# A change to a kernel

A Trainium2 kernel in raw Bass. Each change is traced through the code before it is run; then its result is given, and at the end why.

## The inputs

From the reference program:

~~~python
kernel_name = 'mk_adj_resnorm_d2_adj_r2_8b7bb7'
~~~

The reference program's inputs, by name, type and shape:

~~~text
x: float32 [4096, 128]
adj: float32 [4096, 4096]
L0_gnn_x2: float32 [4096, 128]
L0_gnn_eps1: float32 [1]
L0_gnn_eps2: float32 [1]
L0_gnn_W1: float32 [3, 128, 128]
L0_gnn_b1: float32 [3, 128]
L0_gnn_W2: float32 [3, 128, 128]
L0_gnn_b2: float32 [3, 128]
L0_gnn_Wm: float32 [128, 256]
L0_gnn_bm: float32 [128]
L1_gnn_W_in1: float32 [128, 256]
L1_gnn_b_in1: float32 [256]
L1_gnn_W_out1: float32 [256, 256]
L1_gnn_b_out1: float32 [256]
L1_gnn_W_self1: float32 [128, 256]
L1_gnn_b_self1: float32 [256]
L1_gnn_g1: float32 [256]
L1_gnn_be1: float32 [256]
L1_gnn_W_in2: float32 [256, 128]
L1_gnn_b_in2: float32 [128]
L1_gnn_W_out2: float32 [128, 128]
L1_gnn_b_out2: float32 [128]
L1_gnn_W_self2: float32 [256, 128]
L1_gnn_b_self2: float32 [128]
L1_gnn_g2: float32 [128]
L1_gnn_be2: float32 [128]
~~~

## The kernel

This version passes the check below. Parts that the changes do not touch are left out, as marked.

~~~python
import numpy as np
import concourse.bass as bass
from concourse import mybir
from contextlib import ExitStack
N = 4096
D = 128
DH = 256
LAYERS = 3
TN = N // D
CH = 512
NCH = N // CH
TPC = CH // D
KT = 2
G = TN // KT
XT = 2 * TN // 8
TILES = NCH * G
LOAD = KT * CH
NRAW = 8
NSPLIT = 4
LOOK = 2
THRESH = 1e-06
EPS = 1e-08
LN_EPS = 1e-05
SMALL = 2 * THRESH * N
SUM_LIMIT = 1.5 * N
def gnn_kernel(nc, adj_rows, adj_cols, x_in, x2_in, mlp_w, merge_w, win1_t, wout1, wself1,
               win2_t, wout2, wself2, cols_in, rows_in, eps_in, ident_in, r_dram, out):
    f32, f32r, i32 = mybir.dt.float32, mybir.dt.float32r, mybir.dt.int32
    ALU, ACT, AX = mybir.AluOpType, mybir.ActivationFunctionType, mybir.AxisListType
    ds = bass.ds
    ctx = ExitStack()
    with ctx:
        def sb(name, shape, dt=f32):
            return ctx.enter_context(nc.sbuf_tensor(name, shape, dt))
        def sem(name):
            return ctx.enter_context(nc.semaphore(name))
# ... lines 37 to 47 left out
        w_self1 = sb("w_self1", [128, DH])
        w_c1 = sb("w_c1", [128, DH])
# ... lines 50 to 59 left out
        b_out1 = bias_rows[:, 7 * D:7 * D + DH]
        b_self1 = bias_rows[:, 7 * D + DH:7 * D + 2 * DH]
        bc1_row = sb("bc1_row", [128, DH])
        col_rep = sb("col_rep", [128, 3, 128])
        scale = sb("scale", [128, 2])
        ident = sb("ident", [128, 128])
        ident_r = sb("ident_r", [128, 128], f32r)
        rows01 = sb("rows01", [128, 128], f32r)
        add1 = sb("add1", [128, DH], f32r)
        add2 = sb("add2", [128, DH], f32r)
        part0 = sb("part0", [128, 2])
        ones = sb("ones", [128, 128])
        ln_eps = sb("ln_eps", [128, 1])
        wk = sb("wk", [128, 8, CH])
        axA, axB, m1A, m1B = wk[:, 0, :], wk[:, 1, :], wk[:, 2, :], wk[:, 3, :]
        res0, y0 = wk[:, 4, :], wk[:, 5, :]
        ut, u_n, u_t, h_t = wk[:, 0, :], wk[:, 1, :], wk[:, 2, :], wk[:, 3, :]
        h_n = wk[:, 4, :]
        y1 = wk[:, 5:7, :].rearrange("p a (b n) -> p (a b) n", b=2)
        wk_sum = wk[:, 7, :]
        h2t = sb("h2t", [128, 2, CH])
        z2 = h2t[:, 0, :]
        z3 = h2t[:, 1, :]
        stats = sb("stats", [128, TPC, 6])
        mv = sb("mv", [128, TPC, 2])
        std = sb("std", [128, TPC])
        rstd = sb("rstd", [128, TPC])
        shift = sb("shift", [128, TPC])
        nd = sb("nd", [128, 4, TN])
# ... lines 89 to 96 left out
        qe = sb("qe", [128, TN])
        ne = sb("ne", [128, TN])
        beta = sb("beta", [128, TN])
# ... lines 100 to 102 left out
        big = ctx.enter_context(nc.psum_tensor("big", [128, 4 * CH], f32))
        sm = ctx.enter_context(nc.psum_tensor("sm", [128, 4, CH], f32))
        pair = big[:, 2 * CH:4 * CH].rearrange("p (t n) -> p t n", n=DH)
# ... lines 106 to 109 left out
        biases = sem("biases")
# ... lines 111 to 117 left out
        agg_out = sem("agg_out")
# ... lines 119 to 130 left out
        flag_ps = sem("flag_ps")
        flag_v = sem("flag_v")
        r_rows_sb = sem("r_rows_sb")
        r_stored = sem("r_stored")
        rb_in = sem("rb_in")
        wsum_in = sem("wsum_in")
        wsum_ps = sem("wsum_ps")
        node_v = sem("node_v")
        u_ps = sem("u_ps")
        u_scaled_v = sem("u_scaled_v")
        ht_ps = sem("ht_ps")
        u_scaled = sem("u_scaled")
        u_sb = sem("u_sb")
        ut_ps = sem("ut_ps")
        ut_sb = sem("ut_sb")
        hn_sb = sem("hn_sb")
        o1_ps = sem("o1_ps")
        var1 = sem("var1")
        std1 = sem("std1")
        rstd2 = sem("rstd2")
        z2_sb = sem("z2_sb")
# ... lines 152 to 164 left out
        passed = sem("passed")
        out_done = sem("out_done")
        class Chain:
            def __init__(self, eng, s, per_chunk, c):
                self.eng, self.sem, self.k, self.c, self.n = eng, s, per_chunk, c, 0
            def step(self, ins):
                self.n += 1
                ins.then_inc(self.sem, 1)
            def wait(self):
                wait_ge(self.eng, self.sem, self.c * self.k + self.n)
        def wait_ge(eng, s, value):
            assert not isinstance(value, int) or value > 0
            eng.wait_ge(s, value)
        A_STD, A_H2, A_G2 = (10, 11), (13, 14), (15, 16)
        V_Y1, V_NORM, V_LO = (8, 9), (11, 12), (15, 16)
        P_OUT, P_Z, P_G2 = (5, 6), (9, 10), (11, 13)
        A_G2, V_LO = (15, 15), (15, 15)
        V0, V1, V2 = 5, 6, 8
        def tile(p, c, g):
            return c * G + (p * TILES + g)
        def at(p, c, g):
            if p == 0 and isinstance(c, int):
                return tile(p, c, g) + 2 * (g // 4 + 1)
            return tile(p, c, g) + XT
        def aggregated(eng, p, c):
            wait_ge(eng, used, c * G + (p * TILES + G))
        def slot_of(p, c, g):
            return (at(p, c, g) if p == 0 and isinstance(c, int) else g) % NRAW
        def uses(p, c, g):
            return at(p, c, g) // NRAW + 1 if isinstance(c, int) \
                else c * (G // NRAW) + ((XT + p * TILES + g) // NRAW + 1)
        FEATURES = [(part, b, 6 * part + b) for part in range(XT // 2) for b in range(2)]
        def tile_of(mem, g, n, f=LOAD):
            return mem[:, g % n, 0:f]
        block = ctx.enter_context(nc.Block())
        def sweep(eng, body):
            body(0)
            with eng.Fori(1, NCH) as c:
                body(c)
        @block.sync
        def _(sp):
            def load_features(g):
                for part, b, n in FEATURES:
                    if 4 * part == g:
                        if n >= NRAW:
                            sp.wait_ge(lo_done, n - NRAW + 1)
                        sp.dma_start(raw[:, n % NRAW, :], (x_in, x2_in)[b][:, part * LOAD:(part + 1) * LOAD])\
                          .then_inc(raw_in[n % NRAW], 16)
            for p in range(3):
                def loads(c, p=p):
                    for g in range(G):
                        first = p == 0 and isinstance(c, int)
                        if first:
                            load_features(g)
                        if not (first and at(p, c, g) < NRAW):
                            wait_ge(sp, lo_done, at(p, c, g) - NRAW + 1)
                        src = (adj_rows if p == 0 else adj_cols)[ds(c * G + g, 1)]
                        s = slot_of(p, c, g)
                        sp.dma_start(raw[:, s, :], src.rearrange("a p n -> p (a n)")).then_inc(raw_in[s], 16)
                sweep(sp, loads)
            sp.wait_ge(out_done, 16 * NCH + 16)
        @block.gpsimd
        def _(pool):
# ... lines 228 to 230 left out
            def load_row(n):
                src = r_dram[ds((n % NCH) * TPC, TPC), :].rearrange("t n -> (t n)")
                pool.dma_start(rb[:, ds((n % 2) * CH, CH)], src.partition_broadcast(128)).then_inc(rb_in, 16)
# ... lines 234 to 236 left out
            with pool.Fori(2, 2 * NCH) as n:
                wait_ge(pool, rb_in, n * 16)
                wait_ge(pool, lo_done, n * G + at(1, -1, 0))
                load_row(n)
            pool.wait_ge(rb_in, 16 * 2 * NCH)
        @block.scalar
        def _(act):
            for dst, src in ((mlp[:, :, :], mlp_w), (merge[:, :, :], merge_w), (w_self1[:, :], wself1),
# ... lines 245 to 248 left out
                             (axA[:, 0:DH], win1_t), (m1A, wout1), (y0[:, 0:D], wout2)):
                act.dma_start(dst, src).then_inc(w_in, 16)
            def split_features(g):
                for part, b, n in FEATURES:
                    if 4 * part == g:
                        act.wait_ge(raw_in[n % NRAW], 16 * (n // NRAW + 1))
                        nc.scalar.activation(xs_hi[:, b, part * LOAD:(part + 1) * LOAD], raw[:, n % NRAW, :],
                                             ACT.Copy).then_inc(hi_done, 1)
            def copy_products():
                act.wait_ge(setup, 1)
                act.wait_ge(prod_ps, 1)
                nc.scalar.copy(w_c1[:, :], sm[:, 0, 0:DH])
                nc.scalar.copy(bc1_row[:, :], sm[:, 1, 0:DH])
                nc.scalar.copy(w_2[:, :, 0, :], sm[:, 2, 0:2 * D].rearrange("p (a n) -> p a n", a=2))
                nc.scalar.copy(out2_rows[:, 0:D], sm[:, 3, 0:D]).then_inc(prod_sb, 1)
            def split(p, c, g):
                if p == 0 and isinstance(c, int):
                    split_features(g)
                wait_ge(act, raw_in[slot_of(p, c, g)], 16 * uses(p, c, g))
                if p:
                    wait_ge(act, masked, c * G + ((p - 1) * TILES + g + 1))
                if not (p == 0 and isinstance(c, int) and g < NSPLIT):
                    wait_ge(act, used, tile(p, c, g) - NSPLIT + 1)
                dst = hi[:, g % NSPLIT, :]
                src = raw[:, slot_of(p, c, g), :]
                if p:
                    nc.scalar.activation(dst, src, ACT.Copy).then_inc(hi_done, 1)
                    return
                for k in range(KT):
                    last = nc.scalar.activation(dst[:, k * CH:(k + 1) * CH], src[:, k * CH:(k + 1) * CH], ACT.Copy,
                                                accum_out=s_part[:, ds(c + (g * KT + k) * NCH, 1)])
                last.then_inc(hi_done, 1)
            def normalise(dst, y, width):
                for t in range(TPC):
                    cols = slice(t * width, (t + 1) * width)
                    last = nc.scalar.activation(dst[:, cols], y[:, cols], ACT.Identity, scale=rstd[:, t:t + 1],
                                                bias=shift[:, t:t + 1])
                return last
            def scale_nodes(c, tiles=TPC):
                for t in range(tiles):
                    last = nc.scalar.activation(u_n[:, t * D:(t + 1) * D], sm[:, 0, t * D:(t + 1) * D], ACT.Copy,
                                                scale=qe[:, ds(c * TPC + t, 1)])
                last.then_inc(u_scaled, 1)
            def finish0(g, c):
                if g == 2:
                    aggregated(act, 0, c)
                    bank = (c % 2) * CH
                    nc.scalar.activation(axA, big[:, ds(bank, CH)], ACT.Copy, scale=scale[:, 0:1])
                    nc.scalar.activation(axB, big[:, ds(bank + 2 * CH, CH)], ACT.Copy,
                                         scale=scale[:, 1:2]).then_inc(agg_out, 1)
                if g in (4, 6, 8):
                    layer = (g - 4) // 2
                    wait_ge(act, mlp_ps, c * LAYERS + layer + 1)
                    dst = ((m1A, m1B), (axA, axB))[layer % 2]
                    for b in range(2):
                        last = nc.scalar.activation(dst[b], sm[:, b, :], ACT.Relu,
                                                    bias=bias_cols[:, b * LAYERS + layer:b * LAYERS + layer + 1])
                    last.then_inc(mlp_sb, 1)
                if g == 12:
                    wait_ge(act, var0, c + 1)
                    nc.scalar.activation(std[:, :], mv[:, :, 1], ACT.Sqrt, bias=ln_eps[:, :]).then_inc(std0, 1)
                if g == 13:
                    wait_ge(act, h_nat, c + 1)
                    nc.scalar.activation(h_hi[:, ds(c * CH, CH)], y0, ACT.Copy).then_inc(h_hi_done, 1)
            def finish1(g, c):
                if g == 3:
                    aggregated(act, 1, c)
                    nc.scalar.activation(ut, big[:, ds((c % 2) * CH, CH)], ACT.Copy).then_inc(agg_out, 1)
                if g == 4:
                    wait_ge(act, ht_ps, c + 1)
                    nc.scalar.activation(h_t, sm[:, 2, :], ACT.Copy)
                if g == 5:
                    wait_ge(act, u_ps, c + 1)
                    wait_ge(act, node_v, c + 1)
                    scale_nodes(c, 2)
                if g == 7:
                    wait_ge(act, ut_ps, c + 1)
                    nc.scalar.activation(u_t, sm[:, 1, :], ACT.Copy).then_inc(ut_sb, 1)
                if g in A_STD:
                    half = A_STD.index(g)
                    wait_ge(act, var1, c * 2 + half + 1)
                    nc.scalar.activation(std[:, 2 * half:2 * half + 2], mv[:, 2 * half:2 * half + 2, 1], ACT.Sqrt,
                                         bias=ln_eps[:, :]).then_inc(std1, 1)
                if g in A_H2:
                    half = A_H2.index(g)
                    wait_ge(act, z_ps, c * 2 + half + 1)
                    cols = slice(half * DH, (half + 1) * DH)
                    for b in range(2):
                        last = nc.scalar.activation(h2t[:, b, cols], sm[:, half, b * DH:(b + 1) * DH], ACT.Relu,
                                                    scale=bias_cols[:, 6 + b:7 + b], bias=bias_cols[:, 8 + b:9 + b])
                    last.then_inc(h2_sb, 1)
                for half in (h for h in range(2) if A_G2[h] == g):
                    wait_ge(act, g2_ps, c * 2 + half + 1)
                    g2 = sm[:, 2 + half, :].rearrange("p (b m n) -> p b m n", b=2, m=2)
                    for m, dst in enumerate((t_hi, own_hi)):
                        last = nc.scalar.activation(dst[:, ds(c * CH + half * DH, DH)].rearrange("p (t n) -> p t n", n=D),
                                                    g2[:, :, m, :], ACT.Copy)
                    last.then_inc(g2_sb, 1)
            def finish2(g, c):
                if g == 3:
                    aggregated(act, 2, c)
                    nc.scalar.activation(ut, big[:, ds((c % 2) * CH, CH)], ACT.Copy).then_inc(agg_out, 1)
                if g == 5:
                    wait_ge(act, t_ps, c + 1)
                    scale_nodes(c)
                if g in (8, 12):
                    k = (g - 8) // 4
                    wait_ge(act, var2, c * 2 + k + 1)
                    nc.scalar.activation(std[:, :], mv[:, :, 1], ACT.Sqrt, bias=ln_eps[:, :]).then_inc(std2, 1)
                if g == 9:
                    wait_ge(act, rstd2, c + 1)
                    normalise(z2, u_n, D).then_inc(z2_sb, 1)
                if g == 13:
                    wait_ge(act, out_sb, c + 1)
                    act.dma_start(out[ds(c, 1)].rearrange("a p n -> p (a n)"), z3).then_inc(out_done, 16)
            finish = (finish0, finish1, finish2)
            for p in range(3):
                def chunk(c, p=p):
                    first = isinstance(c, int)
                    for g in range(G):
                        split(p, c, g)
                        if first and p == 0 and g == 9:
                            copy_products()
                        if first and p:
                            finish[p - 1](g, NCH - 1)
                        elif not first:
                            finish[p](g, c - 1)
# ... lines 376 to 379 left out
        def _(dve):
            def set_up():
                dve.sem_inc(out_done, 16)
                nc.vector.memset(ones[:, :], 1.0).then_inc(biases, 1)
                nc.vector.memset(w_acc[:, :], 0.0)
                nc.vector.memset(ln_eps[:, :], LN_EPS)
                dve.wait_ge(w_in, 16 * 12)
                dve.wait_ge(biases, 1)
                nc.vector.tensor_scalar(scale[:, :], scale[:, :], 1.0, 1.0, ALU.add, ALU.add)
                nc.vector.tensor_tensor(b_out1, b_out1, b_self1, ALU.add)
# ... lines 390 to 400 left out
            def split_features(g):
                for part, b, n in FEATURES:
                    if 4 * part == g:
                        cols = slice(part * LOAD, (part + 1) * LOAD)
                        dve.wait_ge(hi_done, n + 1)
                        nc.vector.tensor_tensor(xs_lo[:, b, cols], raw[:, n % NRAW, :], xs_hi[:, b, cols].bitcast(f32),
                                                ALU.subtract).then_inc(lo_done, 1)
            def split(p, c, g):
                first = p == 0 and isinstance(c, int)
                s = slot_of(p, c, g)
                src, low = raw[:, s, :], lo[:, g % NSPLIT, :]
                if first:
                    split_features(g)
                if p == 0:
                    wait_ge(dve, raw_in[s], 16 * uses(p, c, g))
                    if not (first and g < NSPLIT):
                        wait_ge(dve, used, tile(p, c, g) - NSPLIT + 1)
                    nc.vector.scalar_tensor_tensor(low, src, SMALL, src, ALU.is_le, ALU.logical_and,
                                                   accum_out=small_n[:, ds(c * G + g, 1)]).then_inc(count_done, 1)
                    wait_ge(dve, count_done, c * G + g + 1)
                wait_ge(dve, hi_done, at(p, c, g) + 1)
                nc.vector.tensor_tensor(low, src, hi[:, g % NSPLIT, :].bitcast(f32), ALU.subtract)\
                    .then_inc(lo_done, 1)
            def mask(p, c, g, flag):
                n = c * G + ((p - 1) * TILES + g)
                src = raw[:, g % NRAW, :]
                with dve.If(flag == 1):
# ... lines 428 to 439 left out
                    else:
# ... lines 441 to 451 left out
                        wait_ge(dve, gen, before + 3)
                        nc.vector.tensor_tensor(acc, acc, parts[1], ALU.add).then_inc(masked, 1)
                with dve.Else():
                    dve.sem_inc(masked, 1)
            def layer_norm_stats(chain, y, width, ready, tiles=range(TPC)):
                chain.wait()
                for t in tiles:
                    last = nc.vector.bn_stats(stats[:, t, :], y[:, t * width:(t + 1) * width])
                chain.step(last)
                chain.wait()
                dve.sem_inc(passed, 1)
                for t in tiles:
                    last = nc.vector.bn_aggr(mv[:, t, :], stats[:, t, :])
                last.then_inc(ready, 1)
            def normalise(chain, dst, y, width, tiles=slice(0, TPC)):
                chain.step(nc.vector.reciprocal(rstd[:, tiles], std[:, tiles]))
                chain.wait()
                for t in range(tiles.start, tiles.stop):
                    cols = slice(t * width, (t + 1) * width)
                    last = nc.vector.tensor_scalar(dst[:, cols], y[:, cols], mv[:, t, 0:1], rstd[:, t:t + 1],
                                                   ALU.subtract, ALU.mult)
                return last
            chains = {}
            def factor_and_shift(chain):
                chain.step(nc.vector.reciprocal(rstd[:, :], std[:, :]))
                chain.wait()
                return nc.vector.scalar_tensor_tensor(shift[:, :], mv[:, :, 0], -1.0, rstd[:, :], ALU.mult, ALU.mult)
            def row4(row):
                return row.rearrange("p (a n) -> p a n", a=1).broadcast_to([128, TPC, row.shape[-1]])
            def t4(x):
                return x.rearrange("p (t n) -> p t n", t=TPC)
            def finish0(g, c):
                if g == 6:
                    k = chains[0] = Chain(dve, v0, V0, c)
                    k.step(nc.vector.tensor_tensor(res0, xs_hi[:, 0, ds(c * CH, CH)].bitcast(f32),
                                                   xs_lo[:, 0, ds(c * CH, CH)].bitcast(f32), ALU.add))
                    k.wait()
                    k.step(nc.vector.tensor_tensor(t4(res0), t4(res0), row4(bm_row), ALU.add))
                k = chains.get(0)
                if g == 10:
                    wait_ge(dve, merged, c + 1)
                    k.wait()
                    k.step(nc.vector.tensor_tensor(y0, sm[:, 2, :], res0, ALU.add))
                if g == 11:
# ... lines 496 to 504 left out
            def node_factors(wsum, r, nodes, steps, before):
                rec, has, q, width = nd[:, 1], nd[:, 2], nd[:, 3], wsum.shape[-1]
                rec, has, q = (x[:, 0:width] for x in (rec, has, q))
                nc.vector.tensor_scalar(rec, wsum, EPS, None, ALU.add).then_inc(steps, 1)
                wait_ge(dve, steps, before + 1)
                nc.vector.tensor_scalar(has, wsum, 0.0, None, ALU.is_gt)
                nc.vector.reciprocal(rec, rec).then_inc(steps, 1)
                wait_ge(dve, steps, before + 2)
                nc.vector.tensor_tensor(q, rec, r, ALU.mult)
                nc.vector.tensor_tensor(rec, wsum, rec, ALU.mult)
                nc.vector.tensor_scalar(ne[:, nodes], has, -1.0, 1.0, ALU.mult, ALU.add).then_inc(steps, 1)
                wait_ge(dve, steps, before + 3)
                nc.vector.tensor_tensor(qe[:, nodes], q, has, ALU.mult)
                nc.vector.tensor_tensor(beta[:, nodes], rec, ne[:, nodes], ALU.add).then_inc(steps, 1)
                wait_ge(dve, steps, before + 4)
            def finish1(g, c, flag):
                if g == 0:
                    chains[0] = Chain(dve, v1, V1, c)
                    with dve.If(flag == 1):
                        wait_ge(dve, masked, (c + 1) * G)
                        nc.vector.tensor_copy(wk_sum, w_acc[:, ds((c % 2) * CH, CH)]).then_inc(wsum_in, 1)
                    with dve.Else():
                        dve.sem_inc(wsum_in, 1)
                    nc.vector.tensor_tensor(h_n, h_hi[:, ds(c * CH, CH)].bitcast(f32),
                                            h_lo[:, ds(c * CH, CH)].bitcast(f32), ALU.add).then_inc(hn_sb, 1)
                k = chains.get(0)
                if g == 3:
                    with dve.If(flag == 1):
                        wait_ge(dve, wsum_ps, c + 1)
                        nc.vector.tensor_copy(nd[:, 0, 0:TPC], sm[:, 3, 0:TPC]).then_inc(node_steps, 1)
                        wait_ge(dve, node_steps, c * 5 + 5)
                        node_factors(nd[:, 0, 0:TPC], ones[:, 0:TPC], ds(c * TPC, TPC), node_steps, c * 5 + 5)
                        nc.vector.tensor_copy(nd[:, 0, 0:1], ones[:, 0:1]).then_inc(node_v, 1)
                    with dve.Else():
                        dve.sem_inc(node_v, 1)
                if g == 5:
                    wait_ge(dve, u_ps, c + 1)
                    wait_ge(dve, u_scaled, c + 1)
                    for t in range(2, TPC):
                        last = nc.vector.tensor_scalar(u_n[:, t * D:(t + 1) * D], sm[:, 0, t * D:(t + 1) * D],
                                                       qe[:, ds(c * TPC + t, 1)], None, ALU.mult)
                    last.then_inc(u_scaled_v, 1)
                if g == 6:
                    with dve.If(flag == 1):
                        wait_ge(dve, u_scaled_v, c + 1)
                        for t in range(TPC):
                            cols = slice(t * D, (t + 1) * D)
                            last = nc.vector.scalar_tensor_tensor(u_n[:, cols], h_n[:, cols], ne[:, ds(c * TPC + t, 1)],
                                                                  u_n[:, cols], ALU.mult, ALU.add)
                        last.then_inc(u_sb, 1)
                    with dve.Else():
                        dve.sem_inc(u_sb, 1)
                if g in V_Y1:
                    half = V_Y1.index(g)
                    wait_ge(dve, o1_ps, c * 2 + half + 1)
                    tiles = range(2 * half, 2 * half + 2)
                    for t in tiles:
                        last = nc.vector.scalar_tensor_tensor(y1[:, t, :], bc1_row[:, :], beta[:, ds(c * TPC + t, 1)],
                                                              pair[:, t, :], ALU.mult, ALU.add)
                    k.step(last)
                    layer_norm_stats(k, y1.rearrange("p t n -> p (t n)"), DH, var1, tiles)
                if g in V_NORM:
                    half = V_NORM.index(g)
                    wait_ge(dve, std1, c * 2 + half + 1)
                    flat = y1.rearrange("p t n -> p (t n)")
                    normalise(k, flat, flat, DH, slice(2 * half, 2 * half + 2)).then_inc(z_sb, 1)
                if g == 15:
                    assert k.n == V1, k.n
                    for half in range(2):
                        wait_ge(dve, g2_sb, c * 2 + half + 1)
                        g2 = sm[:, 2 + half, :].rearrange("p (b m n) -> p b m n", b=2, m=2)
                        for m, (up, low) in enumerate(((t_hi, t_lo), (own_hi, own_lo))):
                            cols = ds(c * CH + half * DH, DH)
                            last = nc.vector.tensor_tensor(low[:, cols].rearrange("p (t n) -> p t n", n=D), g2[:, :, m, :],
                                                           up[:, cols].bitcast(f32).rearrange("p (t n) -> p t n", n=D),
                                                           ALU.subtract)
                    last.then_inc(t_lo_done, 1)
            def finish2(g, c, flag):
                if g == 6:
                    k = chains[0] = Chain(dve, v2, V2, c)
                    with dve.If(flag == 1):
                        wait_ge(dve, u_scaled, c + (NCH + 1))
                        for n, part in enumerate((t_hi, t_lo)):
                            for t in range(TPC):
                                cols = slice(t * D, (t + 1) * D)
                                last = nc.vector.scalar_tensor_tensor(
                                    u_n[:, cols], part[:, ds(c * CH + t * D, D)].bitcast(f32),
                                    ne[:, ds(c * TPC + t, 1)], u_n[:, cols], ALU.mult, ALU.add)
                            last.then_inc(own_steps, 1)
                            wait_ge(dve, own_steps, c * 2 + n + 1)
                        nc.vector.tensor_copy(nd[:, 0, 0:1], ones[:, 0:1])
                    with dve.Else():
                        dve.sem_inc(passed, 1)
                    wait_ge(dve, u_scaled, c + (NCH + 1))
                    wait_ge(dve, y2_ps, c + 1)
                    k.step(nc.vector.tensor_tensor(u_n, sm[:, 1, :], u_n, ALU.add))
                k = chains.get(0)
                if g == 7:
                    layer_norm_stats(k, u_n, D, var2)
                if g == 8:
                    wait_ge(dve, std2, c * 2 + 1)
                    factor_and_shift(k).then_inc(rstd2, 1)
                if g == 10:
                    wait_ge(dve, z2_sb, c + 1)
                    k.step(nc.vector.tensor_tensor(t4(z2), t4(z2), row4(g2_row), ALU.mult))
                    k.wait()
                    k.step(nc.vector.tensor_tensor(t4(z2), t4(z2), row4(be2_row), ALU.add))
                if g == 11:
                    k.wait()
                    k.step(nc.vector.scalar_tensor_tensor(z2, z2, 0.0, sm[:, 2, :], ALU.max, ALU.add))
                    layer_norm_stats(k, z2, D, var2)
                if g == 12:
                    wait_ge(dve, std2, c * 2 + 2)
                    wait_ge(dve, out_done, c * 16 + 16)
                    normalise(k, z3, z2, D).then_inc(out_sb, 1)
                    assert k.n == V2, k.n
            def lay_out_biases():
                dve.wait_ge(prod_sb, 1)
                for n, (dst, row) in enumerate(((add1, b_out1), (add2, out2_rows))):
                    high, low = wk[:, 4, 0:DH], wk[:, 4, DH:2 * DH]
                    nc.vector.tensor_copy(dst[:, :], row).then_inc(biases, 1)
                    dve.wait_ge(biases, 4 * n + 2)
                    nc.vector.tensor_tensor(low, row, dst[:, :].bitcast(f32), ALU.subtract).then_inc(biases, 1)
                    dve.wait_ge(biases, 4 * n + 3)
                    nc.vector.tensor_scalar(low, low, part0[:, 1:2], None, ALU.mult).then_inc(biases, 1)
                    dve.wait_ge(biases, 4 * n + 4)
                    nc.vector.scalar_tensor_tensor(dst[:, :], dst[:, :].bitcast(f32), part0[:, 0:1], low,
                                                   ALU.mult, ALU.add).then_inc(biases, 1)
                dve.wait_ge(biases, 9)
            def chunk0(c):
                for g in range(G):
                    split(0, c, g)
                    if isinstance(c, int) and g == 4:
                        set_up()
                    if isinstance(c, int) and g == 12:
                        lay_out_biases()
                    if not isinstance(c, int):
                        finish0(g, c - 1)
# ... lines 643 to 645 left out
            nc.vector.tensor_reduce(s_all[:, :], s_part[:, :].rearrange("p (k c) -> p k c", c=NCH),
                                    axis=AX.X, op=ALU.add).then_inc(totals, 1)
            dve.wait_ge(totals, 1)
            nc.vector.tensor_scalar(over[:, 0:TN], s_all[:, :], SUM_LIMIT, None, ALU.is_ge)
            nc.vector.tensor_scalar(over[:, TN:2 * TN], s_all[:, :], 0.0, None, ALU.is_le)
            nc.vector.tensor_scalar(r_all[:, :], s_all[:, :], EPS, None, ALU.add).then_inc(totals, 1)
            dve.wait_ge(totals, 2)
            nc.vector.reciprocal(r_all[:, :], r_all[:, :])
            nc.vector.tensor_reduce(small_n[:, TILES:TILES + 1], over[:, :], axis=AX.X, op=ALU.add)\
                .then_inc(totals, 1)
            dve.wait_ge(totals, 3)
            nc.vector.tensor_reduce(bad[:, 0:1], small_n[:, :], axis=AX.X, op=ALU.add).then_inc(totals, 1)
            dve.wait_ge(flag_ps, 1)
            nc.vector.tensor_scalar(flag_i[:, :], sm[:, 3, 0:1], 0.0, None, ALU.is_gt)
            nc.vector.tensor_copy(r_rows[:, :], sm[0:TN, 3, 128:256]).then_inc(r_rows_sb, 1)
            dve.wait_ge(r_rows_sb, 1)
            nc.vector.tensor_tensor(ws_fast[:, :], s_all[:, :], r_all[:, :], ALU.mult).then_inc(flag_v, 1)
            dve.wait_ge(flag_v, 1)
            node_factors(ws_fast[:, :], r_all[:, :], slice(0, TN), node_steps, 0)
# ... lines 665 to 667 left out
            for p in (1, 2):
                def chunk(c, p=p, last=False):
                    first = isinstance(c, int) and c == 0
                    for g in range(G):
# ... lines 672 to 689 left out
        def _(pe):
            def weight_products():
                pe.wait_ge(w_in, 16 * 12)
                pe.wait_ge(setup, 1)
                w_in1t = axA[:, 0:DH].rearrange("p (a n) -> p a n", a=2)
                w_out1 = m1A.rearrange("p (a n) -> p a n", a=2)
# ... lines 696 to 700 left out
                for a in range(2):
                    nc.tensor.matmul(sm[:, 2, a * D:(a + 1) * D], w_in2t[:, a, :], w_out2, start=True, stop=True)
                nc.tensor.matmul(sm[:, 3, 0:D], col_rep[:, 2, :], w_out2, start=True, stop=True).then_inc(prod_ps, 1)
            def aggregate(p, c, g):
                feats = [(xs_hi[:, 0, :], xs_lo[:, 0, :]), (xs_hi[:, 1, :], xs_lo[:, 1, :])] if p == 0 \
                    else [(h_hi[:, :], h_lo[:, :])] if p == 1 else [(t_hi, t_lo)]
                if p == 0 and isinstance(c, int) and g % 4 == 0:
                    pe.wait_ge(lo_done, at(p, c, g))
                ts = [g * KT + k for k in range(KT)]
                if p and isinstance(c, int) and ts[0] in (0, TPC * (NCH - 1)):
                    pe.wait_ge(h_lo_done if p == 1 else t_lo_done, NCH if g else NCH - 1)
                slot = g % NSPLIT
                wait_ge(pe, hi_done, at(p, c, g) + 1)
                last = None
                def product(f, weights, moving, t, k, first, final):
                    bank = (c % 2) * CH + f * 2 * CH
                    return nc.tensor.matmul(big[:, ds(bank, CH)], weights[:, t * D:(t + 1) * D],
                                            moving[:, slot, k * CH:(k + 1) * CH], start=first, stop=final)
                for k, t in enumerate(ts):
                    for f, (w_hi, w_lo) in enumerate(feats):
                        product(f, w_hi, hi, t, k, g == 0 and k == 0, False)
                        product(f, w_lo, hi, t, k, False, False)
                wait_ge(pe, lo_done, at(p, c, g) + 1)
                for k, t in enumerate(ts):
                    for f, (w_hi, w_lo) in enumerate(feats):
                        last = product(f, w_hi, lo, t, k, False, g == G - 1 and k == KT - 1)
                last.then_inc(used, 1)
            def finish0(g, c):
                if g in (1, 3, 5):
                    layer = (g - 1) // 2
                    if layer == 0:
                        wait_ge(pe, agg_out, c + 1)
                    else:
                        wait_ge(pe, mlp_sb, c * LAYERS + layer)
                    src = ((axA, axB), (m1A, m1B))[layer % 2]
                    for b in range(2):
# ... lines 737 to 739 left out
                if g == 7:
                    wait_ge(pe, mlp_sb, c * LAYERS + LAYERS)
                    for t in range(TPC):
                        for b, src in enumerate((m1A, m1B)):
# ... lines 744 to 746 left out
            def finish1(g, c, flag):
                if g == 0:
                    wait_ge(pe, wsum_in, c + 1)
                    with pe.If(flag == 1):
                        for t in range(TPC):
                            last = nc.tensor.matmul(sm[:, 3, t:t + 1], wk_sum[:, t * D:(t + 1) * D], ones[:, 0:1],
                                                    start=True, stop=True)
                        last.then_inc(wsum_ps, 1)
                    with pe.Else():
                        pe.sem_inc(wsum_ps, 1)
                if g == 1:
                    wait_ge(pe, hn_sb, c + 1)
                    for t in range(TPC):
                        last = nc.tensor.transpose(sm[:, 2, t * D:(t + 1) * D], h_n[:, t * D:(t + 1) * D], ident[:, :])
                    last.then_inc(ht_ps, 1)
                    wait_ge(pe, agg_out, c + NCH + 1)
                    for t in range(TPC):
                        last = nc.tensor.transpose(sm[:, 0, t * D:(t + 1) * D], ut[:, t * D:(t + 1) * D], ident[:, :])
                    last.then_inc(u_ps, 1)
                if g == 3:
                    wait_ge(pe, u_scaled, c + 1)
                    wait_ge(pe, u_scaled_v, c + 1)
                    wait_ge(pe, u_sb, c + 1)
                    for t in range(TPC):
                        last = nc.tensor.transpose(sm[:, 1, t * D:(t + 1) * D], u_n[:, t * D:(t + 1) * D], ident[:, :])
                    last.then_inc(ut_ps, 1)
                if g in P_OUT:
                    half = P_OUT.index(g)
                    wait_ge(pe, ut_sb, c + 1)
                    for t in range(2 * half, 2 * half + 2):
                        nc.tensor.matmul(pair[:, t, :], rows01[:, :], add1[:, :], start=True, stop=False)
                        nc.tensor.matmul(pair[:, t, :], u_t[:, t * D:(t + 1) * D], w_c1[:, :], start=False, stop=False)
                        last = nc.tensor.matmul(pair[:, t, :], h_t[:, t * D:(t + 1) * D], w_self1[:, :],
                                                start=False, stop=True)
                    last.then_inc(o1_ps, 1)
                if g in P_Z:
                    half = P_Z.index(g)
                    wait_ge(pe, z_sb, c * 2 + half + 1)
                    for b in range(2):
                        for t in range(2):
                            last = nc.tensor.transpose(sm[:, half, b * DH + t * D:b * DH + (t + 1) * D],
                                                       y1[:, 2 * half + t, b * D:(b + 1) * D], ident[:, :])
                    last.then_inc(z_ps, 1)
                if g in P_G2:
                    half = P_G2.index(g)
                    wait_ge(pe, h2_sb, c * 2 + half + 1)
                    for t in range(2 * half, 2 * half + 2):
                        dst = sm[:, 2 + half, (t % 2) * DH:(t % 2 + 1) * DH]
                        nc.tensor.matmul(dst, rows01[:, :], add2[:, :], start=True, stop=False)
                        for b in range(2):
                            last = nc.tensor.matmul(dst, h2t[:, b, t * D:(t + 1) * D],
                                                    w_2[:, b, :, :].rearrange("p a n -> p (a n)"),
                                                    start=False, stop=b == 1)
                    last.then_inc(g2_ps, 1)
            def finish2(g, c):
                if g == 1:
                    wait_ge(pe, agg_out, c + 2 * NCH + 1)
                    for t in range(TPC):
                        last = nc.tensor.transpose(sm[:, 0, t * D:(t + 1) * D], ut[:, t * D:(t + 1) * D], ident[:, :])
                    last.then_inc(t_ps, 1)
                if g == 2:
                    wait_ge(pe, t_lo_done, c + 1)
                    for bank, parts in ((1, (own_hi, own_lo)), (2, (h_hi, h_lo))):
                        for n, part in enumerate(parts):
# ... lines 811 to 814 left out
            for p in range(3):
# ... lines 816 to 833 left out
                if p == 0:
                    pe.wait_ge(totals, 4)
                    nc.tensor.matmul(sm[:, 3, 0:1], ones[:, :], bad[:, 0:1], start=True, stop=True)
                    nc.tensor.transpose(sm[0:TN, 3, 128:256], r_all[:, :], ident[:, :]).then_inc(flag_ps, 1)
                    pe.wait_ge(flag_v, 1)
                    flag = pe.value_load(flag_i[0:1, 0:1], min_val=0, max_val=1)
            for g in range(G):
                finish2(g, NCH - 1)
def kernel(**inputs):
# ... lines 843 to 846 left out
    def blocks(m):
        return np.ascontiguousarray(
            m.reshape(G, KT, 128, NCH, CH).transpose(3, 0, 2, 1, 4)).reshape(NCH * G, 128, LOAD)
    def nodes(x):
        return np.ascontiguousarray(x.reshape(TN, 128, D).transpose(1, 0, 2)).reshape(128, N)
    def halves(w):
        return np.ascontiguousarray(w.reshape(2, 128, -1).transpose(1, 0, 2))
# ... lines 854 to 856 left out
    cols = np.concatenate([
        a[p0 + "b1"].T, a[p0 + "b2"].T, a[p1 + "g1"].reshape(2, 128).T, a[p1 + "be1"].reshape(2, 128).T,
        a[p1 + "b_in1"].reshape(2, 128).T, a[p1 + "b_in2"].reshape(128, 1)], axis=1)
# ... lines 860 to 872 left out
    args = {k: nc.dram_tensor(k, v.shape, f32, kind="ExternalInput").ap() for k, v in arrays.items()}
    args["r_dram"] = nc.dram_tensor("r_dram", (TN, 128), f32).ap()
    args["out"] = nc.dram_tensor("out", (NCH, 128, CH), f32, kind="ExternalOutput").ap()
# ... lines 876 to 880 left out
~~~

## The check

Each version is built for the chip and then run in the instruction-level simulator with its race detector on. The run must end, and the outputs must be finite and agree with the reference within bounds. A version can fail by a data race, a semaphore race, a deadlock, NaN or inf, wrong values, a read of memory that it has not written, or a refusal by the build. The simulator fills memory that was never written with NaN and refuses most reads of bytes that still belong to an earlier tile.

## Change 1, to the kernel above

~~~diff
--- before.py
+++ after.py
@@ -73,7 +73,7 @@
         wk = sb("wk", [128, 8, CH])
         axA, axB, m1A, m1B = wk[:, 0, :], wk[:, 1, :], wk[:, 2, :], wk[:, 3, :]
         res0, y0 = wk[:, 4, :], wk[:, 5, :]
-        ut, u_n, u_t, h_t = wk[:, 0, :], wk[:, 1, :], wk[:, 2, :], wk[:, 3, :]
+        ut, u_n, h_t = wk[:, 0, :], wk[:, 1, :], wk[:, 3, :]
         h_n = wk[:, 4, :]
         y1 = wk[:, 5:7, :].rearrange("p a (b n) -> p (a b) n", b=2)
         wk_sum = wk[:, 7, :]
@@ -137,8 +137,12 @@
         wsum_ps = sem("wsum_ps")
         node_v = sem("node_v")
         u_ps = sem("u_ps")
-        u_scaled_v = sem("u_scaled_v")
         ht_ps = sem("ht_ps")
+        ht_sb = sem("ht_sb")
+        self_ps = sem("self_ps")
+        self_sb = sem("self_sb")
+        lone_ps = sem("lone_ps")
+        lone_steps = sem("lone_steps")
         u_scaled = sem("u_scaled")
         u_sb = sem("u_sb")
         ut_ps = sem("ut_ps")
@@ -175,10 +179,9 @@
         def wait_ge(eng, s, value):
             assert not isinstance(value, int) or value > 0
             eng.wait_ge(s, value)
-        A_STD, A_H2, A_G2 = (10, 11), (13, 14), (15, 16)
-        V_Y1, V_NORM, V_LO = (8, 9), (11, 12), (15, 16)
-        P_OUT, P_Z, P_G2 = (5, 6), (9, 10), (11, 13)
-        A_G2, V_LO = (15, 15), (15, 15)
+        A_HT, A_OWN, A_UT, A_STD, A_H2, A_G2 = 2, (3, 4), 3, (8, 9), (11, 12), (13, 15)
+        V_Y1, V_NORM, V_LO = (6, 7), (9, 10), (14, 15)
+        P_HT, P_SELF, P_OUT, P_Z, P_G2 = 0, (1, 2), (3, 4), (7, 8), (9, 11)
         V0, V1, V2 = 5, 6, 8
         def tile(p, c, g):
             return c * G + (p * TILES + g)
@@ -284,8 +287,8 @@
                     last = nc.scalar.activation(dst[:, cols], y[:, cols], ACT.Identity, scale=rstd[:, t:t + 1],
                                                 bias=shift[:, t:t + 1])
                 return last
-            def scale_nodes(c, tiles=TPC):
-                for t in range(tiles):
+            def scale_nodes(c):
+                for t in range(TPC):
                     last = nc.scalar.activation(u_n[:, t * D:(t + 1) * D], sm[:, 0, t * D:(t + 1) * D], ACT.Copy,
                                                 scale=qe[:, ds(c * TPC + t, 1)])
                 last.then_inc(u_scaled, 1)
@@ -311,19 +314,17 @@
                     wait_ge(act, h_nat, c + 1)
                     nc.scalar.activation(h_hi[:, ds(c * CH, CH)], y0, ACT.Copy).then_inc(h_hi_done, 1)
             def finish1(g, c):
-                if g == 3:
+                if g == A_UT:
                     aggregated(act, 1, c)
                     nc.scalar.activation(ut, big[:, ds((c % 2) * CH, CH)], ACT.Copy).then_inc(agg_out, 1)
-                if g == 4:
+                if g == A_HT:
                     wait_ge(act, ht_ps, c + 1)
-                    nc.scalar.activation(h_t, sm[:, 2, :], ACT.Copy)
-                if g == 5:
-                    wait_ge(act, u_ps, c + 1)
-                    wait_ge(act, node_v, c + 1)
-                    scale_nodes(c, 2)
-                if g == 7:
-                    wait_ge(act, ut_ps, c + 1)
-                    nc.scalar.activation(u_t, sm[:, 1, :], ACT.Copy).then_inc(ut_sb, 1)
+                    nc.scalar.activation(h_t, sm[:, 2, :], ACT.Copy).then_inc(ht_sb, 1)
+                if g in A_OWN:
+                    half = A_OWN.index(g)
+                    wait_ge(act, self_ps, c * 2 + half + 1)
+                    nc.scalar.activation(y1[:, 2 * half:2 * half + 2, :], pair[:, 2 * half:2 * half + 2, :], ACT.Copy)\
+                        .then_inc(self_sb, 1)
                 if g in A_STD:
                     half = A_STD.index(g)
                     wait_ge(act, var1, c * 2 + half + 1)
@@ -515,7 +516,8 @@
                 nc.vector.tensor_scalar(ne[:, nodes], has, -1.0, 1.0, ALU.mult, ALU.add).then_inc(steps, 1)
                 wait_ge(dve, steps, before + 3)
                 nc.vector.tensor_tensor(qe[:, nodes], q, has, ALU.mult)
-                nc.vector.tensor_tensor(beta[:, nodes], rec, ne[:, nodes], ALU.add).then_inc(steps, 1)
+                nc.vector.scalar_tensor_tensor(beta[:, nodes], rec, -1.0, ne[:, nodes], ALU.add, ALU.add)\
+                    .then_inc(steps, 1)
                 wait_ge(dve, steps, before + 4)
             def finish1(g, c, flag):
                 if g == 0:
@@ -537,31 +539,32 @@
                         nc.vector.tensor_copy(nd[:, 0, 0:1], ones[:, 0:1]).then_inc(node_v, 1)
                     with dve.Else():
                         dve.sem_inc(node_v, 1)
-                if g == 5:
-                    wait_ge(dve, u_ps, c + 1)
-                    wait_ge(dve, u_scaled, c + 1)
-                    for t in range(2, TPC):
-                        last = nc.vector.tensor_scalar(u_n[:, t * D:(t + 1) * D], sm[:, 0, t * D:(t + 1) * D],
-                                                       qe[:, ds(c * TPC + t, 1)], None, ALU.mult)
-                    last.then_inc(u_scaled_v, 1)
-                if g == 6:
-                    with dve.If(flag == 1):
-                        wait_ge(dve, u_scaled_v, c + 1)
-                        for t in range(TPC):
-                            cols = slice(t * D, (t + 1) * D)
-                            last = nc.vector.scalar_tensor_tensor(u_n[:, cols], h_n[:, cols], ne[:, ds(c * TPC + t, 1)],
-                                                                  u_n[:, cols], ALU.mult, ALU.add)
-                        last.then_inc(u_sb, 1)
-                    with dve.Else():
-                        dve.sem_inc(u_sb, 1)
                 if g in V_Y1:
                     half = V_Y1.index(g)
                     wait_ge(dve, o1_ps, c * 2 + half + 1)
+                    wait_ge(dve, self_sb, c * 2 + half + 1)
                     tiles = range(2 * half, 2 * half + 2)
                     for t in tiles:
-                        last = nc.vector.scalar_tensor_tensor(y1[:, t, :], bc1_row[:, :], beta[:, ds(c * TPC + t, 1)],
-                                                              pair[:, t, :], ALU.mult, ALU.add)
+                        last = nc.vector.scalar_tensor_tensor(y1[:, t, :], sm[:, half, (t % 2) * DH:(t % 2 + 1) * DH],
+                                                              qe[:, ds(c * TPC + t, 1)], y1[:, t, :],
+                                                              ALU.mult, ALU.add)
                     k.step(last)
+                    with dve.If(flag == 1):
+                        wait_ge(dve, lone_ps, c + 1)
+                        k.wait()
+                        for t in tiles:
+                            last = nc.vector.scalar_tensor_tensor(y1[:, t, :], bc1_row[:, :], beta[:, ds(c * TPC + t, 1)],
+                                                                  y1[:, t, :], ALU.mult, ALU.add)
+                        last.then_inc(lone_steps, 1)
+                        wait_ge(dve, lone_steps, c * 4 + 2 * half + 1)
+                        for t in tiles:
+                            last = nc.vector.scalar_tensor_tensor(y1[:, t, :], pair[:, t, :], ne[:, ds(c * TPC + t, 1)],
+                                                                  y1[:, t, :], ALU.mult, ALU.add)
+                        last.then_inc(lone_steps, 1)
+                        wait_ge(dve, lone_steps, c * 4 + 2 * half + 2)
+                        nc.vector.tensor_copy(nd[:, 0, 0:1], ones[:, 0:1])
+                    with dve.Else():
+                        dve.sem_inc(passed, 1)
                     layer_norm_stats(k, y1.rearrange("p t n -> p (t n)"), DH, var1, tiles)
                 if g in V_NORM:
                     half = V_NORM.index(g)
@@ -620,17 +623,19 @@
                     assert k.n == V2, k.n
             def lay_out_biases():
                 dve.wait_ge(prod_sb, 1)
+                nc.vector.tensor_tensor(b_out1, b_out1, bc1_row[:, :], ALU.add).then_inc(biases, 1)
+                dve.wait_ge(biases, 2)
                 for n, (dst, row) in enumerate(((add1, b_out1), (add2, out2_rows))):
                     high, low = wk[:, 4, 0:DH], wk[:, 4, DH:2 * DH]
                     nc.vector.tensor_copy(dst[:, :], row).then_inc(biases, 1)
-                    dve.wait_ge(biases, 4 * n + 2)
+                    dve.wait_ge(biases, 4 * n + 3)
                     nc.vector.tensor_tensor(low, row, dst[:, :].bitcast(f32), ALU.subtract).then_inc(biases, 1)
-                    dve.wait_ge(biases, 4 * n + 3)
+                    dve.wait_ge(biases, 4 * n + 4)
                     nc.vector.tensor_scalar(low, low, part0[:, 1:2], None, ALU.mult).then_inc(biases, 1)
-                    dve.wait_ge(biases, 4 * n + 4)
+                    dve.wait_ge(biases, 4 * n + 5)
                     nc.vector.scalar_tensor_tensor(dst[:, :], dst[:, :].bitcast(f32), part0[:, 0:1], low,
                                                    ALU.mult, ALU.add).then_inc(biases, 1)
-                dve.wait_ge(biases, 9)
+                dve.wait_ge(biases, 10)
             def chunk0(c):
                 for g in range(G):
                     split(0, c, g)
@@ -754,31 +759,35 @@
                         last.then_inc(wsum_ps, 1)
                     with pe.Else():
                         pe.sem_inc(wsum_ps, 1)
-                if g == 1:
+                if g == P_HT:
                     wait_ge(pe, hn_sb, c + 1)
                     for t in range(TPC):
                         last = nc.tensor.transpose(sm[:, 2, t * D:(t + 1) * D], h_n[:, t * D:(t + 1) * D], ident[:, :])
                     last.then_inc(ht_ps, 1)
-                    wait_ge(pe, agg_out, c + NCH + 1)
-                    for t in range(TPC):
-                        last = nc.tensor.transpose(sm[:, 0, t * D:(t + 1) * D], ut[:, t * D:(t + 1) * D], ident[:, :])
-                    last.then_inc(u_ps, 1)
-                if g == 3:
-                    wait_ge(pe, u_scaled, c + 1)
-                    wait_ge(pe, u_scaled_v, c + 1)
-                    wait_ge(pe, u_sb, c + 1)
-                    for t in range(TPC):
-                        last = nc.tensor.transpose(sm[:, 1, t * D:(t + 1) * D], u_n[:, t * D:(t + 1) * D], ident[:, :])
-                    last.then_inc(ut_ps, 1)
+                if g in P_SELF:
+                    half = P_SELF.index(g)
+                    wait_ge(pe, ht_sb, c + 1)
+                    for t in range(2 * half, 2 * half + 2):
+                        nc.tensor.matmul(pair[:, t, :], rows01[:, :], add1[:, :], start=True, stop=False)
+                        last = nc.tensor.matmul(pair[:, t, :], h_t[:, t * D:(t + 1) * D], w_self1[:, :],
+                                                start=False, stop=True)
+                    last.then_inc(self_ps, 1)
                 if g in P_OUT:
                     half = P_OUT.index(g)
-                    wait_ge(pe, ut_sb, c + 1)
+                    wait_ge(pe, agg_out, c + NCH + 1)
                     for t in range(2 * half, 2 * half + 2):
-                        nc.tensor.matmul(pair[:, t, :], rows01[:, :], add1[:, :], start=True, stop=False)
-                        nc.tensor.matmul(pair[:, t, :], u_t[:, t * D:(t + 1) * D], w_c1[:, :], start=False, stop=False)
-                        last = nc.tensor.matmul(pair[:, t, :], h_t[:, t * D:(t + 1) * D], w_self1[:, :],
-                                                start=False, stop=True)
+                        last = nc.tensor.matmul(sm[:, half, (t % 2) * DH:(t % 2 + 1) * DH], ut[:, t * D:(t + 1) * D],
+                                                w_c1[:, :], start=True, stop=True)
                     last.then_inc(o1_ps, 1)
+                if g == P_OUT[0]:
+                    wait_ge(pe, self_sb, c * 2 + 2)
+                    with pe.If(flag == 1):
+                        for t in range(TPC):
+                            last = nc.tensor.matmul(pair[:, t, :], h_t[:, t * D:(t + 1) * D], w_c1[:, :],
+                                                    start=True, stop=True)
+                        last.then_inc(lone_ps, 1)
+                    with pe.Else():
+                        pe.sem_inc(lone_ps, 1)
                 if g in P_Z:
                     half = P_Z.index(g)
                     wait_ge(pe, z_sb, c * 2 + half + 1)
~~~

### Trace

1. Hunks in order.
 - Views: `u_t` (`wk` row 2) dropped; `ut`, `u_n`, `h_t` keep rows 0, 1, 3.
 - Semaphores: `u_scaled_v` removed; `ht_sb`, `self_ps`, `self_sb`, `lone_ps`, `lone_steps` added.
 - Step constants for ACT, DVE and PE in layer 1 replaced.
 - ACT `scale_nodes`: the `tiles` argument goes.
 - ACT `finish1`: h_t copy gains `ht_sb`; new copy of `pair` into `y1`; the `scale_nodes(c, 2)` block and the `u_t` copy removed, with their waits on `u_ps`, `node_v`, `ut_ps`.
 - DVE `node_factors`: `beta` becomes rec - 1 + ne.
 - DVE `finish1`: u_n scaling and the `u_sb` block removed; `y1` now accumulates from `sm[:, half]`, with a flagged branch using `pair`.
 - `lay_out_biases`: `bc1_row` added into `b_out1`; counts shifted by one.
 - PE `finish1`: new self, out and lone matmuls; the u_n transposes removed with waits on `u_scaled`, `u_scaled_v`, `u_sb`.

2. Arithmetic. Does the new form equal the old? Old: (qe·u + ne·h)·w_c1 + beta·bc1 + self + add1. New: self + add1 + bc1, plus qe·(u·w_c1), plus under the flag ne·(h·w_c1) + (beta - 1)·bc1. Row scaling commutes with the right product. With the flag clear, the omitted terms vanish where has = 1 and wsum/(wsum + EPS) is about 1. The value holds up to rounding.

3. `biases` counts. The memset of `ones` gives 1, the new add gives 2. For n = 0: 3, 4, 5, 6 against waits 3, 4, 5; for n = 1: 7, 8, 9, 10 against waits 7, 8, 9; the final wait is 10. `bc1_row` is written by ACT before the copy carrying `prod_sb`, which DVE waits on. Any PE wait on `biases` would be in left-out lines; nothing is claimed about it.

4. `pair` hazards. `pair` covers `big` banks 2 and 3; half 0 is bank 2, half 1 is bank 3. Phases 1 and 2 aggregate with f = 0 only, so banks 0 and 1. PE writes half 0, incs `self_ps`, ACT reads at g = 3 and incs `self_sb`; half 1 at g = 4. The lone matmuls wait for `self_sb, c * 2 + 2`, which for c = 0 is 2, both halves. The next chunk's self matmuls wait on `ht_sb`, which ACT raises after having waited on this chunk's `var1`, itself after DVE's `lone_steps` waits. Each group opens with `start=True`, and the groups sharing a bank run one after the other, as the Trainium skill's PSUM page requires for accumulation. Closed by `wait_ge(pe, self_sb, c * 2 + 2)`.

5. `sm` banks. P_OUT half 0 writes bank 0 at g = 3, DVE reads it at g = 6, P_Z half 0 overwrites it at g = 7 only after `z_sb`. Half 1 is the same on bank 1. Before the next chunk's P_OUT, ACT's read of z is ordered through `h2_sb`. Bank 2 takes h transposes at g = 0 after `hn_sb`, which DVE raises after its g2 reads at g = 15, and those waited for ACT's `g2_sb`. No clash.

6. `y1` rows 5 and 6. Now ACT is the first writer, while row 5 is also `y0` from layer 0. Could DVE's last use of `y0` be open? ACT's write follows `self_ps`, which follows `ht_sb`, `ht_ps`, `hn_sb`; DVE raises `hn_sb` from an instruction issued in a later chunk, after the layer 0 finishes, and PE's phase 1 also waits on `h_lo_done` for all chunks. The lines that read `y0` on DVE are left out, but the chain covers them. On later chunks the PE transposes of `y1` reach ACT through `z_ps`.

7. `qe` read by ACT in layer 2 after the `node_v` wait is gone. DVE's `node_factors` ends in a wait on its steps at g = 3; `var1` is raised at g = 6, and ACT waits on `var1`. Ordered without `node_v`.

8. Step distances in layer 1. ACT's split at g needs `used` through g - 4. PE 1 needs ACT 2, PE 3 needs ACT 4, PE 7 needs DVE 9 which needs ACT 8, PE 9 needs ACT 11, PE 11 needs ACT 12: none is more than two ahead. ACT 3, 4 need PE 1, 2; ACT 8, 9 need DVE 6, 7; ACT 11, 12 need PE 7, 8; ACT 13, 15 need PE 9, 11. DVE 15 needs ACT 15, as the earlier constants also had. `lone_steps`: two increments per half, four per chunk, waits 1, 2, 3, 4 for c = 0. `Chain` steps: 2 + 2 + 1 + 1 = 6 = V1. No cycle in layer 1.

9. The removed increments. `u_scaled` is raised by `last.then_inc(u_scaled, 1)` inside `scale_nodes`. Callers before: `scale_nodes(c, 2)` in `finish1`, eight times, and `scale_nodes(c)` in `finish2`. The first caller is deleted. Who still counts on those eight? DVE `finish2` at g == 6 keeps, untouched by any hunk and outside the flag branch:
 `wait_ge(dve, u_scaled, c + (NCH + 1))`.
 For c = 0 this asks for 9. ACT in `finish2(5, 0)` raises it to 1. For c = 3 it would ask 12 against 4; for c = 7, 16 against 8. No added line increments `u_scaled`. The hunk offsets around it (old 568 to new 571, old 620 to new 623) agree, so `finish2` is unaltered.

10. Could ACT run ahead and reach 9? At c = 0, g = 8 ACT waits on `var2, c * 2 + k + 1` = 1, raised by DVE in `layer_norm_stats` at g == 7, after the blocked wait. ACT halts at g = 8 with `u_scaled` = 1. PE's aggregation needs `lo_done` from DVE and stops too; SP stops on `lo_done`. `out_done` never reaches its final value. The flagged branch has the same wait, so both flag values stop.

11. Other operands: DVE instructions take at most one PSUM input each (`sm` or `pair`) with `y1` in SBUF, and the ACT copy of `pair` to SBUF is fp32. `w_c1` is [128, 256], and each output is 256 fp32 within one bank. No refusal in sight.

12. Weighing: layers 0 and 1 trace clean in the printed lines. At the first layer 2 finish, DVE waits for `u_scaled` at 9 when only 1 can arrive, on every schedule. The forecast is a hang in phase 2, with no earlier fault found.

Verdict before the run: it deadlocks (chance of passing: 3 in 100).

### Result

The version deadlocked.

~~~text
DeadlockException: Deadlock detected!
simulate(): machine quiescent with 10 timeline(s) still parked — deadlock:
  Core 0: DVE waits for ACT, ACT waits for DVE.
  The program has branches, so an instruction said to be still to come may never run.
  Core 0: DVE is stuck at I-4612 (EventSemaphore, just before kernel.py:603): u_scaled (Sem147) is 1 and must be >= 9. ACT I-1604 (Activation, kernel.py:292) adds 1 on each pass of its loop, and ACT is stuck in that loop at I-1638; 1 more instruction would add to it.
  Core 0: ACT is stuck at I-1638 (Activation, kernel.py:358): var2 (Sem167) is 0 and must be >= 1. DVE I-4667 (BNStatsAggregate, kernel.py:465) would add 1, but comes 25 instructions after I-4612, where DVE is stuck; 5 more instructions would add to it.
  Core 0: SP is stuck at I-6752 (FusedRegOps, just before kernel.py:226): lo_done (Sem117) is 287 and must be >= 288. DVE I-4315 (TensorTensor, kernel.py:423) adds 1 on each pass of its loop, and DVE is stuck in that loop at I-4612; 31 more instructions would add to it.
  Core 0: PL is stuck at I-6754 (FusedRegOps, just before kernel.py:236): lo_done (Sem117) is 287 and must be >= 296. DVE I-4315 (TensorTensor, kernel.py:423) adds 1 on each pass of its loop, and DVE is stuck in that loop at I-4612; 31 more instructions would add 
~~~

## Trying a fix

Step 9 found it: DVE, parked just before line 603, wants `u_scaled` at 9, the `c + (NCH + 1)` of chunk 0, while `scale_nodes` on ACT has given 1. Step 10 explains `var2` at 0. Both `finish2` waits need the offset without the eight deleted increments.

~~~diff
--- before.py
+++ after.py
@@ -587,5 +587,5 @@
                     k = chains[0] = Chain(dve, v2, V2, c)
                     with dve.If(flag == 1):
-                        wait_ge(dve, u_scaled, c + (NCH + 1))
+                        wait_ge(dve, u_scaled, c + 1)
                         for n, part in enumerate((t_hi, t_lo)):
                             for t in range(TPC):
@@ -599,5 +599,5 @@
                     with dve.Else():
                         dve.sem_inc(passed, 1)
-                    wait_ge(dve, u_scaled, c + (NCH + 1))
+                    wait_ge(dve, u_scaled, c + 1)
                     wait_ge(dve, y2_ps, c + 1)
                     k.step(nc.vector.tensor_tensor(u_n, sm[:, 1, :], u_n, ALU.add))
~~~

`scale_nodes` now raises `u_scaled` once per layer 2 chunk, so `c + 1` counts exactly the increment for chunk c. The next increment follows ACT's waits on `var2`, which DVE raises after this wait, so it cannot race. The remaining risk is a fault that the hang hid late in layer 2, or a value error from the new `beta` arithmetic; steps 2 to 8 make both unlikely. Chance of passing: 90 in 100.

The patched version passed the check.

The run confirms that the patch cures the deadlock in the simulator; the patched version was not run on a chip. No order is added and no part of the change is given up. The wait under `flag == 1` was not tested alone: the stop lay outside that branch, so the clear flag was taken. For a fault late in layer 2, "steps 2 to 8 make both unlikely" leans too far: of the layer 2 finish they trace only the `qe` read in step 7.

## Why change 1 failed

A wait for at least a count can pass only if increments that add up to that count can be made without the waiting engine getting past that wait. The rule comes from the code and the message. Before the change, the layer 1 calls of `scale_nodes` supplied the part of the target written as `NCH`. The Trainium skill's page on debugging hangs lists unsatisfiable semaphore waits as a cause, so a chip would hang too.

The trace in hindsight. The forecast before the first run was right. Step 9 decided it by listing the callers of `scale_nodes`, and step 10 followed the stop to ACT, PE and SP. The order after the repair is the old one: the add still follows ACT's scaling of the same chunk. The patched version passes with only these two waits changed, which supports the closures in steps 2 to 8 and 11 in the simulator on the paths that ran. The arithmetic under `flag == 1` may not have been run.

To carry over. When a change deletes a block that increments a semaphore, list every wait on that semaphore that remains, and recount each target without the deleted increments; an offset such as `NCH + 1` may stand for them.
